# A change to a kernel

A Trainium2 kernel in raw Bass for eight cores. Each change is traced through the code before it is run; then its result is given, and at the end why.

## The inputs

From the reference program:

~~~python
kernel_name = 'mk_adj_preln_d1_adj_r2_b5b278'
_drawn_inputs = setup_inputs
def setup_inputs(seed: int=0):
    np.random.seed(seed)
    _w = jnp.asarray
    def _rec_inputs():
        import jax
        import jax.numpy as jnp
        _gk = jax.random.key(seed)
        x = -0.0001538 + 1 * jax.random.normal(jax.random.fold_in(_gk, 1), (8, 1024, 384), jnp.float32)
        _a = jax.random.bernoulli(jax.random.fold_in(_gk, 2), 0.00195312, (8, 1024, 1024))
        _af = _a.astype(jnp.float32)
        _af = _af * jax.random.uniform(jax.random.fold_in(_gk, 3), (8, 1024, 1024), jnp.float32, 0.05, 0.999992)
        adj = _af
        return (x, adj)
    x, adj = _rec_inputs()
    def _L0_gnn_setup():
        import jax, jax.numpy as jnp
        import numpy as np
        B, N, D, H = (8, 512, 384, 12)
        HD = D // H
        def _split_heads(x):
            b, n, _ = x.shape
            return x.reshape(b, n, H, HD).transpose(0, 2, 1, 3)
        key = jax.random.key(seed)
        ks = jax.random.split(key, 10)
        input_graph = jax.random.normal(ks[0], (B, N, D), dtype=jnp.float32)
        u = jax.random.uniform(ks[1], (B, N, N), dtype=jnp.float32)
        keep = jax.random.uniform(ks[2], (B, N, N)) < 0.15
        adj = jnp.where(keep, u, 0.0)
        s = 1.0 / np.sqrt(D)
        Wq = jax.random.normal(ks[3], (D, D), dtype=jnp.float32) * s
        bq = jnp.zeros((D,), dtype=jnp.float32)
        Wk = jax.random.normal(ks[4], (D, D), dtype=jnp.float32) * s
        bk = jnp.zeros((D,), dtype=jnp.float32)
        Wv = jax.random.normal(ks[5], (D, D), dtype=jnp.float32) * s
        bv = jnp.zeros((D,), dtype=jnp.float32)
        beta = jnp.asarray(0.1, dtype=jnp.float32)
        return {'input_graph': input_graph, 'adj': adj, 'Wq': Wq, 'bq': bq, 'Wk': Wk, 'bk': bk, 'Wv': Wv, 'bv': bv, 'beta': beta}
    _L0_gnn_all = _L0_gnn_setup()
    _L0_gnn_in = {k: v for k, v in _L0_gnn_all.items() if k in ('Wq', 'bq', 'Wk', 'bk', 'Wv', 'bv', 'beta')}
    del _L0_gnn_all
    return {'x': x, 'adj': adj, 'L0_gnn_Wq': _L0_gnn_in['Wq'], 'L0_gnn_bq': _L0_gnn_in['bq'], 'L0_gnn_Wk': _L0_gnn_in['Wk'], 'L0_gnn_bk': _L0_gnn_in['bk'], 'L0_gnn_Wv': _L0_gnn_in['Wv'], 'L0_gnn_bv': _L0_gnn_in['bv'], 'L0_gnn_beta': _L0_gnn_in['beta']}
def setup_inputs(seed=0):
    import zlib
    import numpy as np
    out = dict(_drawn_inputs(seed))
    spreads = {'L0_gnn_bq': (0.0, 0.776), 'L0_gnn_bk': (0.0, 0.8), 'L0_gnn_bv': (0.0, 0.1)}
    factors = {}
    for name, (base, spread) in spreads.items():
        noise = np.random.default_rng([zlib.crc32(name.encode()), seed]).standard_normal(out[name].shape)
        drawn = base * np.exp(spread * noise) if base else spread * noise
        out[name] = jnp.asarray(drawn.astype(out[name].dtype))
    for name, factor in factors.items():
        out[name] = (out[name] * factor).astype(out[name].dtype)
    return out
~~~

## The kernel

This version passes the check below. Parts that the changes do not touch are left out, as marked.

~~~python
import math
from contextlib import ExitStack
import concourse.bass as bass
from concourse import mybir
B, N, D, H = 8, 1024, 384, 12
HD = D // H
P = 128
NT = N // P
KC = D // P
GH = P // HD
NG = H // GH
CW = 512
NHALF = N // CW
TPH = CW // P
EPS = 1e-5
SCALE = 1.0 / math.sqrt(HD)
MASKED = 9.0e15
BIG = 3.0e38
TERMS = ((0, 0), (1, 0), (0, 1))
SK = len(TERMS) * HD
PAIR = 2
PAIRS = NT // PAIR
S_SLOTS = 2
P_SLOTS = 4
T_SLOTS = 2 * GH
UNITS = H * NT
PAIR_UNITS = PAIR * H
GROUP_UNITS = PAIR * GH
GROUPS = UNITS // GROUP_UNITS
BLOCKS = 2 * KC * NHALF
K_BLOCKS = KC * NHALF
LAST_UNITS = UNITS - GROUP_UNITS
ROUND = 4
ROUNDS = UNITS // ROUND
WEIGH_FROM = 3
T_BANKS = 3
K0, K1, Q0, Q1 = range(4)
BLOCK_ORDER = ((K0, 0), (Q0, 0), (K0, 1), (Q0, 1), (K1, 0), (K1, 1), (K0, 2), (K1, 2), (Q0, 2),
               (Q1, 0), (Q1, 1), (Q1, 2))
FIRST_OF_HALF1 = BLOCK_ORDER.index((K1, 0))
TURN_DURING = BLOCK_ORDER.index((Q0, 1))
LOW_LAST = (0, 2, 1)
FIRST_TILES = 2
W_PIECES = ((0, 1), (1, KC))
ADD_FROM = (0, 1, 2, 4, 5, GROUPS - 1)
LATE_V = 2
EARLY_BLOCKS = BLOCKS - KC
STD_TILES = ((0, 2), (2, TPH), (TPH, NT))
WARM_UP = 12
WARM_AFTER = (0, 7)
X_TILES = ((0, 1), (1, 2), (2, 3), (3, TPH), (TPH, 6), (6, NT))
DMA = 16
STACKED = DMA * len(TERMS)
DVE_MASKS = 2
def piece(c):
    return 0 if c == 0 else 1
def unit(u):
    pair, r = divmod(u, PAIR_UNITS)
    h, s = divmod(r, PAIR)
    if u >= LAST_UNITS:
        s, j = divmod(u - LAST_UNITS, GH)
        h = H - GH + j
    return PAIR * pair + s, h, s
def turned_to(u):
    t, h, s = unit(u)
    return (t // PAIR * H + h) % T_SLOTS, s
def visit(q):
    w = q - WEIGH_FROM
    return divmod(w, 2) if 0 <= w < 2 * (GROUPS - 1) else None
def finished(q):
    n, half = divmod(q - WEIGH_FROM, 2)
    return n if half == 1 and 0 <= n < GROUPS - 1 else None
def turned_order():
    order = []
    def turn(u, half):
        if 0 <= u < UNITS:
            order.append((u, half))
# ... lines 78 to 90 left out
    banks, last, here = {}, {}, {}
# ... lines 92 to 94 left out
        here[b] = turned
    return banks, last
T_BANK, T_BEFORE = turned_order()
def gnn_layer_kernel(nc, x, adj, Wq, bq, Wk, bk, Wv, bv, beta, out):
    fp32, f32r = mybir.dt.float32, mybir.dt.float32r
    ALU, ACT = mybir.AluOpType, mybir.ActivationFunctionType
    x_t = x.rearrange("(t p) d -> p t d", p=P)
    ctx = ExitStack()
    with ctx:
        def sb(name, shape, where=ctx):
            return where.enter_context(nc.sbuf_tensor(name, shape, fp32))
        def bank(name, banks=1):
            return ctx.enter_context(nc.psum_tensor(name, [P, banks, CW], fp32))
        def sem(name):
            return ctx.enter_context(nc.semaphore(name))
        ident = sb("ident", [P, P])
# ... lines 111 to 116 left out
        veps, rstd, expo = (sb(n, [P, NT]) for n in ("veps", "rstd", "expo"))
        v = sb("v", [P, NT, D])
        adj_t = sb("adj_t", [P, N])
        mask = [sb(f"mask{i}", [P, N]) for i in range(2 * PAIR)]
        adj_early = mask[DVE_MASKS:2 * DVE_MASKS]
        nmax = [sb(f"nmax{i}", [P, PAIR, H]) for i in range(2)]
        rsum = [sb(f"rsum{i}", [P, PAIR, H]) for i in range(2)]
        rinv = [sb(f"rinv{i}", [P, GH, PAIR]) for i in range(2)]
        r_block = [sb(f"r_block{i}", [P, GH, PAIR]) for i in range(2)]
        oT = sb("oT", [P, PAIR, P])
        x_last = sb("x_last", [P, PAIR, P])
        o_sb = [sb(f"o_sb{i}", [P, PAIR, P]) for i in range(2)]
        x_res = [sb(f"x_res{i}", [P, PAIR * GH, HD]) for i in range(2)]
        xb = sb("xb", [P, NT, D])
        ks = sb("ks", [SK, H, N])
        with ExitStack() as early:
            w_raw = [sb(f"w_raw{i}", [P, KC, D], early) for i in range(3)]
        qs = sb("qs", [SK, H, CW])
        with ExitStack() as early:
# ... lines 136 to 149 left out
        def stage(s, c, part):
            return k_stage[c][:, part, CW * s:CW * (s + 1)] if s < Q0 else q_stage[:, c, part]
        def h_half(part, i, half):
            return (hT0, hT1)[half][:, part, i]
        def h_tile(part, t):
            return (hT0, hT1)[t // TPH][:, part, :, t % TPH]
        ps_s = bank("ps_s", 2 * S_SLOTS)
        ps_t = [bank(f"ps_t{i}") for i in range(T_BANKS)]
        ps_o = bank("ps_o")
        ps_h = (*ps_t, ps_o)
        ps_v = (ps_o, ps_t[2])
        def kq_bank(m):
            return ps_s[:, m % 4] if m < EARLY_BLOCKS else ps_o[:, 0]
# ... lines 163 to 193 left out
        exp_done = sem("exp_done")
        t_done = [sem(f"t_done{i}") for i in range(2)]
        pt_moved = [sem(f"pt_moved{i}") for i in range(2)]
        pv_done = sem("pv_done")
        ri_done = sem("ri_done")
        r_ld = sem("r_ld")
        o_done, o_scaled = sem("o_done"), sem("o_scaled")
        res_done = sem("res_done")
        last_pv_done, last_o_moved = sem("last_pv_done"), sem("last_o_moved")
        last_ot_done, last_ri_done = sem("last_ot_done"), sem("last_ri_done")
        last_o_done, last_res_done = sem("last_o_done"), sem("last_res_done")
        xr_ld, xl_ld = sem("xr_ld"), sem("xl_ld")
        out_st = sem("out_st")
        block = ctx.enter_context(nc.Block())
        def stack_q0(queue, c, j):
            for g, (_, b) in enumerate(TERMS):
                queue.dma_start(qs[HD * g:HD * (g + 1), GH * c + j, :],
                                stage(Q0, c, b)[HD * j:HD * (j + 1)]).then_inc(st_q0[c][j], DMA)
        @block.sync
        def _(sp):
            def load_x(i):
                tiles = slice(*X_TILES[i])
                sp.dma_start(xb[:, tiles, :], x_t[:, tiles, :]).then_inc(x_ld[i], DMA)
            def load_w(i, src, ld, n):
                cols = slice(P * W_PIECES[n][0], P * W_PIECES[n][1])
                sp.dma_start(w_raw[i][:, :, cols], src.rearrange("(c p) n -> p c n", p=P)[:, :, cols]).then_inc(ld, DMA)
            for i in range(4):
                load_x(i)
            load_w(0, Wk, wk_ld[0], 0)
            load_w(1, Wq, wq_ld[0], 0)
            for i, src in enumerate((bk, bq)):
                sp.dma_start(b_rows[KC * i:KC * (i + 1), :], src.rearrange("(c p) -> c p", p=P)).then_inc(b_ld, DMA)
            load_x(4)
            load_x(5)
            load_w(0, Wk, wk_ld[1], 1)
            load_w(1, Wq, wq_ld[1], 1)
            sp.dma_start(w_raw[2][:], Wv.rearrange("(c p) n -> p c n", p=P)).then_inc(wv_ld, DMA)
            sp.dma_start(nbeta[:], beta.rearrange("(o n) -> o n", o=1).to_broadcast([P, 1])).then_inc(beta_ld, DMA)
            for t in range(DVE_MASKS):
                sp.dma_start(adj_early[t][:], adj[P * t:P * (t + 1), :]).then_inc(adj_early_ld, DMA)
            sp.dma_start(b_v[:], bv.rearrange("(o n) -> o n", o=1).to_broadcast([P, D])).then_inc(bv_ld, DMA)
            def stack_k(c, j):
                for g, (a, _) in enumerate(TERMS):
                    sp.dma_start(ks[HD * g:HD * (g + 1), GH * c + j, :],
                                 k_stage[c][HD * j:HD * (j + 1), a]).then_inc(st_k[c][j], DMA)
            for c in range(KC):
                sp.wait_ge(kq_lo, BLOCK_ORDER.index((K1, c)) + 1)
                for j in range(GH):
                    stack_k(c, j)
            sp.wait_ge(kq_lo, BLOCK_ORDER.index((Q0, KC - 1)) + 1)
            for j in range(GH):
                stack_q0(sp, KC - 1, j)
            def stack_q1(j):
                for g, (_, b) in enumerate(TERMS):
                    sp.dma_start(qs[HD * g:HD * (g + 1), j::GH, :],
                                 q_stage[HD * j:HD * (j + 1), :, b]).then_inc(st_q1[j], DMA)
            def rows(a, pair):
                return a[PAIR * P * pair:PAIR * P * (pair + 1), :]
            def by_block(a, n, j):
                pair, g = divmod(n, NG)
                return rows(a, pair).rearrange("(b r) (g j d) -> g j r b d", r=HD, j=GH, d=HD)[g, j]
            def load_x_res(n):
                if n >= 2:
                    sp.wait_ge(out_st, DMA * GH * (n - 1))
                for j in range(GH):
                    sp.dma_start(x_res[n % 2][HD * j:HD * (j + 1)], by_block(x, n, j)).then_inc(xr_ld, DMA)
            def relay_sums(n):
                sp.wait_ge(ri_done, n + 1)
                if n >= 2:
                    sp.wait_ge(res_done, n - 1)
                for j in range(GH):
                    for b in range(GH):
                        sp.dma_start(r_block[n % 2][HD * j:HD * (j + 1), b],
                                     rinv[n % 2][HD * b:HD * (b + 1), j]).then_inc(r_ld, DMA)
            load_x_res(0)
            load_x_res(1)
            sp.dma_start(x_last[:], rows(x, PAIRS - 1).rearrange("(s p) d -> p s d", p=P)[:, :, D - P:D]).then_inc(xl_ld, DMA)
            for n in range(GROUPS - 1):
                relay_sums(n)
                if n == NG:
                    for j in range(GH):
                        sp.wait_ge(qk_done, PAIR_UNITS + PAIR * (H - GH + j + 1))
                        if j == 0:
                            sp.wait_ge(late_lo, KC)
                        stack_q1(j)
                sp.wait_ge(res_done, n + 1)
                for j in range(GH):
                    sp.dma_start(by_block(out, n, j), x_res[n % 2][HD * j:HD * (j + 1)]).then_inc(out_st, DMA)
                if n + 2 < GROUPS - 1:
                    load_x_res(n + 2)
            for s in range(PAIR):
                sp.wait_ge(last_res_done, s + 1)
                sp.dma_start(rows(out, PAIRS - 1)[P * s:P * (s + 1), D - P:D], x_last[:, s]).then_inc(out_st, DMA)
            sp.wait_ge(out_st, DMA * (GH * (GROUPS - 1) + PAIR))
        @block.gpsimd
        def _(pool):
            nc.gpsimd.memset(ident[:], 0.0).then_inc(c_set, 1)
            nc.gpsimd.memset(expo[:], -0.5).then_inc(c_set, 1)
            pool.wait_ge(c_set, 2)
            nc.gpsimd.affine_select(out=ident[:], in_=ident[:], compare_op=ALU.not_equal, fill=1.0, base=0,
                                    pattern=[[-1, P]], channel_multiplier=1).then_inc(c_set, 1)
            def load_adj(t):
                pool.dma_start(adj_t[:], adj[P * t:P * (t + 1), :]).then_inc(adj_ld, DMA)
            def invert_std(i):
                part = slice(*STD_TILES[i])
                pool.wait_ge(ve_done, i + 1)
                nc.gpsimd.tensor_tensor(rstd[:, part], veps[:, part], expo[:, part], ALU.pow).then_inc(rstd_done, 1)
            invert_std(0)
            invert_std(1)
            invert_std(2)
            pool.wait_ge(wk_hi, len(W_PIECES))
            pool.wait_ge(xn_done, NT)
            cols = slice(P * (KC - 1), P * KC)
            nc.gpsimd.tensor_tensor(wk[:, 1, :, cols].bitcast(f32r), w_raw[0][:, :, cols], wk[:, 0, :, cols],
                                    ALU.subtract).then_inc(wk_last_lo, 1)
            load_adj(DVE_MASKS)
            for c in range(KC - 1):
                pool.wait_ge(kq_lo, BLOCK_ORDER.index((Q0, c)) + 1)
                if c == 0:
                    pool.wait_ge(wk_lo, KC - 1)
                    pool.wait_ge(wk_last_lo, 1)
                    pool.wait_ge(wq_lo, KC)
                else:
                    pool.wait_ge(wv_lo, 1)
                for j in range(GH):
                    stack_q0(pool, c, j)
            def add_x(n):
                pair, g = divmod(n, NG)
                o = o_sb[n % 2][:].rearrange("p s (b d) -> p s b d", d=HD)
                pool.wait_ge(o_done, n + 1)
                pool.wait_ge(r_ld, DMA * GH * GH * (n + 1))
                nc.gpsimd.tensor_tensor(o, o, r_block[n % 2][:].rearrange("p b s -> p s b").unsqueeze(3).to_broadcast([P, PAIR, GH, HD]),
                                        ALU.mult).then_inc(o_scaled, 1)
                pool.wait_ge(o_scaled, n + 1)
                pool.wait_ge(xr_ld, DMA * GH * (n + 1))
                cols = x_res[n % 2][:].rearrange("p b d -> p (b d)")
                nc.gpsimd.tensor_tensor(cols, o_sb[n % 2][:].rearrange("p s n -> p (s n)"), cols, ALU.add).then_inc(res_done, 1)
            def finish_late():
                pool.wait_ge(bv_ld, DMA)
                for t in range(NT - LATE_V, NT):
                    pool.wait_ge(v_copied, t - (NT - LATE_V) + 1)
                    nc.gpsimd.tensor_tensor(v[:, t, :], v[:, t, :], b_v[:], ALU.add).then_inc(v_biased, 1)
                for m in range(EARLY_BLOCKS, BLOCKS):
                    s, c = BLOCK_ORDER[m]
                    high, low = stage(s, c, 0), stage(s, c, 1)
                    pool.wait_ge(late_full, m - EARLY_BLOCKS + 1)
                    nc.gpsimd.tensor_copy(high.bitcast(f32r), low).then_inc(late_hi, 1)
                    pool.wait_ge(late_hi, m - EARLY_BLOCKS + 1)
                    nc.gpsimd.tensor_tensor(low.bitcast(f32r), low, high, ALU.subtract).then_inc(late_lo, 1)
            pool.wait_ge(m_done, DVE_MASKS)
            for t in range(DVE_MASKS, NT):
                m = mask[t % (2 * PAIR)]
                pool.wait_ge(adj_ld, DMA * (t - DVE_MASKS + 1))
                if t >= 2 * PAIR:
                    pool.wait_ge(max_done, PAIR_UNITS * (t // PAIR - 1))
                nc.gpsimd.tensor_scalar(m[:], adj_t[:], 0.0, MASKED, ALU.is_le, ALU.mult).then_inc(m_part, 1)
                nc.gpsimd.tensor_scalar(adj_t[:], adj_t[:], nbeta[:, 0:1], None, ALU.mult).then_inc(m_part, 1)
                pool.wait_ge(m_part, 2 * (t - DVE_MASKS) + 2)
                nc.gpsimd.tensor_tensor(m[:], m[:], adj_t[:], ALU.add).then_inc(m_done, 1)
                if t + 1 < NT:
                    pool.wait_ge(m_done, t + 1)
                    load_adj(t + 1)
                if t == DVE_MASKS:
                    finish_late()
                if t + 1 >= 2 * PAIR:
                    for n in range(ADD_FROM[t + 1 - 2 * PAIR], ADD_FROM[t + 2 - 2 * PAIR]):
                        add_x(n)
        @block.scalar
        def _(act):
            def split_wk(n):
                cols = slice(P * W_PIECES[n][0], P * W_PIECES[n][1])
                act.wait_ge(wk_ld[n], DMA)
                nc.scalar.copy(wk[:, 0, :, cols].bitcast(f32r), w_raw[0][:, :, cols]).then_inc(wk_hi, 1)
            def split_wq(n):
                cols = slice(P * W_PIECES[n][0], P * W_PIECES[n][1])
                act.wait_ge(wq_ld[n], DMA)
                nc.scalar.activation(wq[:, 0, :, cols].bitcast(f32r), w_raw[1][:, :, cols], ACT.Copy,
                                     scale=-SCALE).then_inc(wq_hi, 1)
            def split_h(t):
                act.wait_ge(ht_mm, t + 1)
                nc.scalar.activation(h_tile(0, t).bitcast(f32r),
                                     ps_h[t % 4][:, 0, 0:D].rearrange("p (c n) -> p c n", c=KC),
                                     ACT.Relu).then_inc(h_hi, 1)
            def stage_high(m):
                s, c = BLOCK_ORDER[m]
                act.wait_ge(kq_mm, m + 1)
                if m == 0:
                    act.wait_ge(b_moved, 2)
                nc.scalar.activation(stage(s, c, 0).bitcast(f32r), kq_bank(m), ACT.Identity,
                                     bias=(b_k if s < Q0 else nbq)[:, c:c + 1]).then_inc(kq_hi, 1)
# ... lines 384 to 394 left out
            for t in range(TPH, NT):
                split_h(t)
            act.wait_ge(wv_ld, DMA)
            nc.scalar.copy(wv[:, 0].bitcast(f32r), w_raw[2][:]).then_inc(wv_hi, 1)
            for m in range(3, EARLY_BLOCKS):
                stage_high(m)
            def copy_v(t):
                act.wait_ge(v_mm, t + 1)
                nc.scalar.copy(v[:, t, :], ps_v[t % 2][:, 0, 0:D]).then_inc(v_copied, 1)
            def stage_full(m):
                s, c = BLOCK_ORDER[m]
                act.wait_ge(kq_mm, m + 1)
                for j in range(GH):
                    act.wait_ge(st_q0[c][j], STACKED)
                nc.scalar.activation(stage(s, c, 1), kq_bank(m), ACT.Identity,
                                     bias=nbq[:, c:c + 1]).then_inc(late_full, 1)
            def exponentials(u):
                t, h, s = unit(u)
                pair = t // PAIR
                act.wait_ge(max_done, u + 1)
                if u % PAIR_UNITS == 0 and pair >= 2:
                    act.wait_ge(ri_done, NG * (pair - 1))
                p = prob[u % P_SLOTS]
                nc.scalar.activation(p[:], p[:], ACT.Exp, bias=nmax[pair % 2][:, s, h:h + 1], scale=-1.0,
                                     accum_out=rsum[pair % 2][:, s, h:h + 1]).then_inc(exp_done, 1)
            def move_pt(u, half):
                act.wait_ge(t_done[half], u + 1)
                if u >= 2 * GROUP_UNITS:
                    act.wait_ge(pv_done, u // GROUP_UNITS - 1)
                if u in (4, 8):
                    for j in range(GH):
                        act.wait_ge(st_k[u // 4][j], STACKED)
                slot, s = turned_to(u)
                nc.scalar.copy(pT[slot][:, TPH * half:TPH * (half + 1), s],
                               ps_t[T_BANK[u, half]][:, 0].rearrange("p (k n) -> p k n", k=TPH)).then_inc(pt_moved[half], 1)
            def move_last_o(s):
                act.wait_ge(last_pv_done, s + 1)
                nc.scalar.copy(oT[:, s], ps_s[:, s, 0:P]).then_inc(last_o_moved, 1)
            def move(u):
                if u >= 0:
                    move_pt(u, 1)
            for q in range(ROUNDS):
                u = ROUND * q
                exponentials(u)
# ... lines 439 to 456 left out
        def _(dve):
            def statistics(t):
                for i, (first, _) in enumerate(X_TILES):
                    if t == first:
                        dve.wait_ge(x_ld[i], DMA)
                nc.vector.bn_stats(stats[:, t, :], xb[:, t, :]).then_inc(bn_done, 1)
            def moments(i):
                tiles, part = range(*STD_TILES[i]), slice(*STD_TILES[i])
                for t in tiles:
                    dve.wait_ge(bn_done, t + 1)
                    nc.vector.bn_aggr(mv[:, t, :], stats[:, t, :]).then_inc(mv_done, 1)
                dve.wait_ge(mv_done, part.stop)
                nc.vector.tensor_scalar(veps[:, part], mv[:, part, 1], EPS, None, ALU.add).then_inc(ve_done, 1)
            def normalise(t):
                for i, (first, _) in enumerate(STD_TILES):
                    if t == first:
                        dve.wait_ge(rstd_done, i + 1)
                nc.vector.tensor_scalar(xb[:, t, :], xb[:, t, :], mv[:, t, 0:1], rstd[:, t:t + 1],
                                        ALU.subtract, ALU.mult).then_inc(xn_done, 1)
            def split_h(t):
                dve.wait_ge(h_hi, t + 1)
                nc.vector.scalar_tensor_tensor(h_tile(1, t).bitcast(f32r),
                                               ps_h[t % 4][:, 0, 0:D].rearrange("p (c n) -> p c n", c=KC), 0.0,
                                               h_tile(0, t), ALU.max, ALU.subtract).then_inc(h_lo, 1)
            def stage_low(m):
                s, c = BLOCK_ORDER[m]
                dve.wait_ge(kq_hi, m + 1)
                nc.vector.scalar_tensor_tensor(stage(s, c, 1).bitcast(f32r), kq_bank(m),
                                               (b_k if s < Q0 else nbq)[:, c:c + 1], stage(s, c, 0),
                                               ALU.add, ALU.subtract).then_inc(kq_lo, 1)
            def split_wk(c):
                cols = slice(P * c, P * (c + 1))
                dve.wait_ge(wk_hi, piece(c) + 1)
                nc.vector.tensor_tensor(wk[:, 1, :, cols].bitcast(f32r), w_raw[0][:, :, cols], wk[:, 0, :, cols],
                                        ALU.subtract).then_inc(wk_lo, 1)
            def split_wq(c):
                cols = slice(P * c, P * (c + 1))
                dve.wait_ge(wq_hi, piece(c) + 1)
                nc.vector.scalar_tensor_tensor(wq[:, 1, :, cols].bitcast(f32r), w_raw[1][:, :, cols], -SCALE,
                                               wq[:, 0, :, cols], ALU.mult, ALU.subtract).then_inc(wq_lo, 1)
            def move_v(t):
                dve.wait_ge(v_mm, t + 1)
                nc.vector.tensor_tensor(v[:, t, :], ps_v[t % 2][:, 0, 0:D], b_v[:], ALU.add).then_inc(v_ev, 1)
            def make_mask(t):
                if t == 0:
                    dve.wait_ge(adj_early_ld, DMA * DVE_MASKS)
                nc.vector.tensor_scalar(mask[t][:], adj_early[t][:], 0.0, MASKED, ALU.is_le, ALU.mult).then_inc(m_set, 1)
                dve.wait_ge(m_set, t + 1)
                nc.vector.scalar_tensor_tensor(mask[t][:], adj_early[t][:], nbeta[:, 0:1], mask[t][:],
                                               ALU.mult, ALU.add).then_inc(m_done, 1)
# ... lines 507 to 541 left out
            dve.wait_ge(wv_hi, 1)
            nc.vector.tensor_tensor(wv[:, 1].bitcast(f32r), w_raw[2][:], wv[:, 0], ALU.subtract).then_inc(wv_lo, 1)
            dve.wait_ge(beta_ld, DMA)
            nc.vector.tensor_scalar(nbeta[:], nbeta[:], -1.0, None, ALU.mult).then_inc(c_neg, 1)
            dve.wait_ge(c_neg, 1)
            for m in range(5, EARLY_BLOCKS):
# ... lines 548 to 553 left out
            def masked_max(u):
                t, h, s = unit(u)
                dve.wait_ge(qk_done, u + 1)
                if u >= P_SLOTS:
                    dve.wait_ge(t_done[1], u - P_SLOTS + 1)
                if h == 0:
                    dve.wait_ge(m_done, t + 1)
                b = 2 * (u % S_SLOTS)
                nc.vector.tensor_tensor_reduce(
                    out=prob[u % P_SLOTS][:], in0=ps_s[:, b:b + 2, :],
                    in1=mask[t % (2 * PAIR)][:].rearrange("p (a n) -> p a n", a=2), scale=1.0, scalar=BIG,
                    op0=ALU.add, op1=ALU.min, accum_out=nmax[t // PAIR % 2][:, s, h:h + 1]).then_inc(max_done, 1)
            def move_pt(u, half):
                dve.wait_ge(t_done[half], u + 1)
                if u >= 2 * GROUP_UNITS:
                    dve.wait_ge(pv_done, u // GROUP_UNITS - 1)
                if u in (4, 8):
                    for j in range(GH):
                        dve.wait_ge(st_k[u // 4][j], STACKED)
                slot, s = turned_to(u)
                nc.vector.tensor_copy(pT[slot][:, TPH * half:TPH * (half + 1), s],
                                      ps_t[T_BANK[u, half]][:, 0].rearrange("p (k n) -> p k n", k=TPH)).then_inc(pt_moved[half], 1)
            def invert_sums(n):
                pair, g = divmod(n, NG)
                dve.wait_ge(exp_done, GROUP_UNITS * (n + 1))
                if n >= 2:
                    dve.wait_ge(r_ld, DMA * GH * GH * (n - 1))
                nc.vector.reciprocal(rinv[n % 2][:].rearrange("p h s -> p s h"), rsum[pair % 2][:, :, GH * g:GH * (g + 1)]).then_inc(ri_done, 1)
            def turn_blocks(n):
                dve.wait_ge(pv_done, n + 1)
                if n >= 2:
                    dve.wait_ge(res_done, n - 1)
                nc.vector.transpose(o_sb[n % 2][:].rearrange("p s n -> p (s n)"), ps_o[:, 0, 0:PAIR * P]).then_inc(o_done, 1)
            def invert_last_sums(s):
                dve.wait_ge(exp_done, LAST_UNITS + GH * (s + 1))
                if s == 0:
                    dve.wait_ge(r_ld, DMA * GH * GH * (GROUPS - 2))
                nc.vector.reciprocal(rinv[(GROUPS - 1) % 2][:, :, s], rsum[(PAIRS - 1) % 2][:, s, H - GH:H]).then_inc(last_ri_done, 1)
            def divide_last(s):
                dve.wait_ge(last_ri_done, s + 1)
                dve.wait_ge(last_ot_done, s + 1)
                if s == 0:
                    dve.wait_ge(res_done, GROUPS - 2)
                nc.vector.tensor_tensor(o_sb[(GROUPS - 1) % 2][:, s].rearrange("p (h d) -> p h d", h=GH),
                                        ps_s[:, 2 + s, 0:P].rearrange("p (h d) -> p h d", d=HD),
                                        rinv[(GROUPS - 1) % 2][:, :, s].unsqueeze(2).to_broadcast([P, GH, HD]),
                                        ALU.mult).then_inc(last_o_done, 1)
            def add_last_x(s):
                dve.wait_ge(last_o_done, s + 1)
                if s == 0:
                    dve.wait_ge(xl_ld, DMA)
                nc.vector.tensor_tensor(x_last[:, s], o_sb[(GROUPS - 1) % 2][:, s], x_last[:, s], ALU.add).then_inc(last_res_done, 1)
            def move(u):
                if u >= 0:
                    move_pt(u, 0)
            for q in range(ROUNDS):
                u = ROUND * q
                masked_max(u)
                masked_max(u + 1)
                move(u - 2)
                move(u - 1)
                masked_max(u + 2)
                move(u)
                masked_max(u + 3)
                move(u + 1)
                n = finished(q + 1)
                if n is not None:
                    invert_sums(n)
                n = finished(q)
                if n is not None:
                    turn_blocks(n)
            turn_blocks(GROUPS - 2)
            move(UNITS - 2)
            invert_last_sums(0)
            move(UNITS - 1)
            invert_last_sums(1)
            for s in range(PAIR):
                divide_last(s)
                add_last_x(s)
        @block.tensor
        def _(pe):
            pe.wait_ge(c_set, 3)
            def warm(times):
                for _ in range(times):
                    nc.tensor.matmul(ps_s[:, 1, 0:P], ident[:], ident[:], start=True, stop=True)
            def turn_h(t):
                pe.wait_ge(xn_done, t + 1)
                if t >= 4:
                    pe.wait_ge(h_lo, t - 3)
                for c in range(KC):
                    last = nc.tensor.transpose(ps_h[t % 4][:, 0, P * c:P * (c + 1)],
                                               xb[:, t, P * c:P * (c + 1)], ident[:])
                last.then_inc(ht_mm, 1)
            def order_of_terms(m):
                return LOW_LAST if m < FIRST_OF_HALF1 else tuple(range(len(TERMS)))
# ... lines 649 to 676 left out
            def project_first(n, tiles):
                a, b = TERMS[n]
                pe.wait_ge(wk_lo if a else wk_hi, 1)
                pe.wait_ge(h_lo if b else h_hi, tiles.stop)
                for i in range(KC):
                    last = nc.tensor.matmul(ps_s[:, 0, P * tiles.start:P * tiles.stop], wk[:, a, i, 0:P].bitcast(f32r),
                                            hT0[:, b, i, tiles.start:tiles.stop].bitcast(f32r),
                                            start=(n == i == 0), stop=(n == LOW_LAST[-1] and i == KC - 1))
                if n == LOW_LAST[-1] and tiles.stop == TPH:
                    last.then_inc(kq_mm, 1)
            def turn_biases():
                pe.wait_ge(b_ld, 2 * DMA)
                nc.tensor.transpose(ps_s[:, 3, 0:2 * KC], b_rows[:], ident[0:2 * KC, 0:2 * KC]).then_inc(b_mm, 1)
            def project_v(t):
                if t == 0:
                    pe.wait_ge(wv_lo, 1)
                if t >= 2:
                    pe.wait_ge(v_ev, t - 1)
                for n, (a, b) in enumerate(TERMS):
                    for i in range(KC):
                        last = nc.tensor.matmul(ps_v[t % 2][:, 0, 0:D], h_tile(a, t)[:, i].bitcast(f32r),
                                                wv[:, b, i].bitcast(f32r),
                                                start=(n == i == 0), stop=(n == len(TERMS) - 1 and i == KC - 1))
                last.then_inc(v_mm, 1)
# ... lines 701 to 719 left out
            def wait_bank(turned):
                last = T_BEFORE[turned]
                if last is None:
                    if T_BANK[turned] == 2:
                        pe.wait_ge(v_copied, LATE_V)
                else:
                    pe.wait_ge(pt_moved[last[1]], last[0] + 1)
            def turn_probs(u, half):
                if half == 0:
                    pe.wait_ge(exp_done, u + 1)
                wait_bank((u, half))
                for k in range(TPH):
                    cols = slice(CW * half + P * k, CW * half + P * (k + 1))
                    last = nc.tensor.transpose(ps_t[T_BANK[u, half]][:, 0, P * k:P * (k + 1)], prob[u % P_SLOTS][:, cols], ident[:])
                last.then_inc(t_done[half], 1)
            def weigh_values(n, half):
                g = n % NG
                pe.wait_ge(pt_moved[half], GROUP_UNITS * (n + 1))
                if half == 0:
                    if n >= 1:
                        pe.wait_ge(o_done, n)
                    else:
                        pe.wait_ge(late_full, KC)
                        pe.wait_ge(v_ev, NT - LATE_V)
                        pe.wait_ge(v_biased, LATE_V)
                for k in range(TPH * half, TPH * (half + 1)):
                    for j in range(GH):
                        h = GH * g + j
                        last = nc.tensor.matmul(ps_o[HD * j:HD * (j + 1), 0, 0:PAIR * P], v[:, k, HD * h:HD * (h + 1)],
                                                pT[(GH * n + j) % T_SLOTS][:, k], start=(k == 0), stop=(k == NT - 1))
                if half == 1:
                    last.then_inc(pv_done, 1)
            def weigh_last_values(s):
                pe.wait_ge(max_done, UNITS - 1)
                for k in range(NT):
                    if k % TPH == 0:
                        pe.wait_ge(pt_moved[k // TPH], LAST_UNITS + GH * (s + 1))
                    for j in range(GH):
                        h = H - GH + j
                        last = nc.tensor.matmul(ps_s[HD * j:HD * (j + 1), s, 0:P], v[:, k, HD * h:HD * (h + 1)],
                                                pT[turned_to(LAST_UNITS + j)[0]][:, k, s], start=(k == 0), stop=(k == NT - 1))
                last.then_inc(last_pv_done, 1)
            def turn_last_output(s):
                pe.wait_ge(last_o_moved, s + 1)
                pe.wait_ge(max_done, UNITS)
                nc.tensor.transpose(ps_s[:, 2 + s, 0:P], oT[:, s], ident[:]).then_inc(last_ot_done, 1)
            warm(WARM_UP)
            for t in range(FIRST_TILES):
                turn_h(t)
                warm(WARM_AFTER[t])
            for n in LOW_LAST[:-1]:
                project_first(n, slice(0, FIRST_TILES))
# ... lines 772 to 789 left out
            def turn(u, half):
                if u >= 0:
                    turn_probs(u, half)
# ... lines 793 to 818 left out
                turn(u, 1)
            turn(UNITS - 3, 0)
            turn(UNITS - 3, 1)
            weigh_values(GROUPS - 2, 1)
            turn(UNITS - 2, 0)
            turn(UNITS - 2, 1)
            turn(UNITS - 1, 0)
            turn(UNITS - 1, 1)
            weigh_last_values(0)
            weigh_last_values(1)
            turn_last_output(0)
            turn_last_output(1)
BATCHED = ("x", "adj")
SHARED = ("L0_gnn_Wq", "L0_gnn_bq", "L0_gnn_Wk", "L0_gnn_bk", "L0_gnn_Wv", "L0_gnn_bv", "L0_gnn_beta")
def kernel(**inputs):
# ... lines 834 to 838 left out
    for name in BATCHED + SHARED:
# ... lines 840 to 843 left out
        args.append(nc.dram_tensor(f"in_{name}", one.shape, mybir.dt.from_np(one.dtype), kind="ExternalInput").ap())
    args.append(nc.dram_tensor("out", (N, D), mybir.dt.float32, kind="ExternalOutput").ap())
# ... lines 846 to 849 left out
~~~

## The check

Each version is built for the chip and then run in the instruction-level simulator with its race detector on. The run must end, and the outputs must be finite and agree with the reference within bounds. A version can fail by a data race, a semaphore race, a deadlock, NaN or inf, wrong values, a read of memory that it has not written, or a refusal by the build. The simulator fills memory that was never written with NaN and refuses most reads of bytes that still belong to an earlier tile. The race detector takes semaphore waits and drains, with what follows from them, as order. Queue order serves between TensorE's matmuls and transposes, except in the row-tile case below; on another engine it does not order a compute instruction's write after an earlier compute instruction's read, whatever the distance. It also counts as data races, when nothing orders them, two engines on one PSUM bank and 32-partition quadrant, reads included; two matmuls from different row tiles of one tiling mode into one bank and quadrant; and two Pool instructions in which different Q7 cores both read or both write the same 16 partitions, the cores being counted from each operand's start partition. A wait on an engine's compute instruction covers its earlier compute instructions. Most reads of SBUF or PSUM bytes last written under another tensor's name are refused, padding included.

## Change 1, to the kernel above

~~~diff
--- before.py
+++ after.py
@@ -33,6 +33,9 @@
 ROUND = 4
 ROUNDS = UNITS // ROUND
 WEIGH_FROM = 3
+BLOCKED = GROUPS - 2
+BATCHES = ((0, NG), (NG, 2 * NG), (2 * NG, 3 * NG), (3 * NG, BLOCKED))
+RELAYED = 16 * GH * GH
 T_BANKS = 3
 K0, K1, Q0, Q1 = range(4)
 BLOCK_ORDER = ((K0, 0), (Q0, 0), (K0, 1), (Q0, 1), (K1, 0), (K1, 1), (K0, 2), (K1, 2), (Q0, 2),
@@ -42,7 +45,7 @@
 LOW_LAST = (0, 2, 1)
 FIRST_TILES = 2
 W_PIECES = ((0, 1), (1, KC))
-ADD_FROM = (0, 1, 2, 4, 5, GROUPS - 1)
+ADD_FROM = (0, 0, 0, 0, 1, len(BATCHES))
 LATE_V = 2
 EARLY_BLOCKS = BLOCKS - KC
 STD_TILES = ((0, 2), (2, TPH), (TPH, NT))
@@ -120,13 +123,13 @@
         mask = [sb(f"mask{i}", [P, N]) for i in range(2 * PAIR)]
         adj_early = mask[DVE_MASKS:2 * DVE_MASKS]
         nmax = [sb(f"nmax{i}", [P, PAIR, H]) for i in range(2)]
-        rsum = [sb(f"rsum{i}", [P, PAIR, H]) for i in range(2)]
-        rinv = [sb(f"rinv{i}", [P, GH, PAIR]) for i in range(2)]
-        r_block = [sb(f"r_block{i}", [P, GH, PAIR]) for i in range(2)]
-        oT = sb("oT", [P, PAIR, P])
-        x_last = sb("x_last", [P, PAIR, P])
-        o_sb = [sb(f"o_sb{i}", [P, PAIR, P]) for i in range(2)]
-        x_res = [sb(f"x_res{i}", [P, PAIR * GH, HD]) for i in range(2)]
+        rsum = [sb(f"rsum{i}", [P, GH, NG, PAIR]) for i in range(2)]
+        rinv = sb("rinv", [P, GH, NG, PAIR])
+        r_block = sb("r_block", [P, GH, NG, PAIR])
+        oT = [sb(f"oT{i}", [P, PAIR, P]) for i in range(2)]
+        o_sb = sb("o_sb", [P, NG, PAIR * P])
+        x_res = sb("x_res", [P, NG, PAIR * GH, HD])
+        x_last = x_res[:, BLOCKED % NG:].rearrange("p s b d -> p s (b d)")
         xb = sb("xb", [P, NT, D])
         ks = sb("ks", [SK, H, N])
         with ExitStack() as early:
@@ -198,10 +201,12 @@
         ri_done = sem("ri_done")
         r_ld = sem("r_ld")
         o_done, o_scaled = sem("o_done"), sem("o_scaled")
+        o_moved, ot_done, o_divided = sem("o_moved"), sem("ot_done"), sem("o_divided")
+        x_added = sem("x_added")
         res_done = sem("res_done")
         last_pv_done, last_o_moved = sem("last_pv_done"), sem("last_o_moved")
         last_ot_done, last_ri_done = sem("last_ot_done"), sem("last_ri_done")
-        last_o_done, last_res_done = sem("last_o_done"), sem("last_res_done")
+        last_res_done = sem("last_res_done")
         xr_ld, xl_ld = sem("xr_ld"), sem("xl_ld")
         out_st = sem("out_st")
         block = ctx.enter_context(nc.Block())
@@ -252,39 +257,47 @@
             def by_block(a, n, j):
                 pair, g = divmod(n, NG)
                 return rows(a, pair).rearrange("(b r) (g j d) -> g j r b d", r=HD, j=GH, d=HD)[g, j]
-            def load_x_res(n):
-                if n >= 2:
-                    sp.wait_ge(out_st, DMA * GH * (n - 1))
-                for j in range(GH):
-                    sp.dma_start(x_res[n % 2][HD * j:HD * (j + 1)], by_block(x, n, j)).then_inc(xr_ld, DMA)
-            def relay_sums(n):
-                sp.wait_ge(ri_done, n + 1)
-                if n >= 2:
-                    sp.wait_ge(res_done, n - 1)
+            def last_cols(a, first, count):
+                cols = slice(first, first + count)
+                return rows(a, PAIRS - 1).rearrange("(s p) d -> p s d", p=P)[:, :, cols]
+            def load_x_res(i):
+                if i > 0:
+                    sp.wait_ge(out_st, DMA * GH * BATCHES[i - 1][1])
+                for n in range(*BATCHES[i]):
+                    for j in range(GH):
+                        sp.dma_start(x_res[HD * j:HD * (j + 1), n % NG], by_block(x, n, j)).then_inc(xr_ld, DMA)
+            def relay_sums(i):
+                here = slice(0, BATCHES[i][1] - BATCHES[i][0])
+                sp.wait_ge(ri_done, i + 1)
+                if i > 0:
+                    sp.wait_ge(o_scaled, BATCHES[i - 1][1])
                 for j in range(GH):
                     for b in range(GH):
-                        sp.dma_start(r_block[n % 2][HD * j:HD * (j + 1), b],
-                                     rinv[n % 2][HD * b:HD * (b + 1), j]).then_inc(r_ld, DMA)
-            load_x_res(0)
-            load_x_res(1)
-            sp.dma_start(x_last[:], rows(x, PAIRS - 1).rearrange("(s p) d -> p s d", p=P)[:, :, D - P:D]).then_inc(xl_ld, DMA)
-            for n in range(GROUPS - 1):
-                relay_sums(n)
-                if n == NG:
+                        sp.dma_start(r_block[HD * j:HD * (j + 1), b, here],
+                                     rinv[HD * b:HD * (b + 1), j, here]).then_inc(r_ld, DMA)
+            def store(i):
+                sp.wait_ge(res_done, i + 1)
+                for n in range(*BATCHES[i]):
+                    for j in range(GH):
+                        sp.dma_start(by_block(out, n, j), x_res[HD * j:HD * (j + 1), n % NG]).then_inc(out_st, DMA)
+            for i in range(len(BATCHES)):
+                load_x_res(i)
+                if i == PAIRS - 1:
+                    sp.dma_start(x_last, last_cols(x, D - 2 * P, 2 * P)).then_inc(xl_ld, DMA)
+                if i == 1:
                     for j in range(GH):
                         sp.wait_ge(qk_done, PAIR_UNITS + PAIR * (H - GH + j + 1))
                         if j == 0:
                             sp.wait_ge(late_lo, KC)
                         stack_q1(j)
-                sp.wait_ge(res_done, n + 1)
-                for j in range(GH):
-                    sp.dma_start(by_block(out, n, j), x_res[n % 2][HD * j:HD * (j + 1)]).then_inc(out_st, DMA)
-                if n + 2 < GROUPS - 1:
-                    load_x_res(n + 2)
+                relay_sums(i)
+                store(i)
+            sp.wait_ge(x_added, 1)
+            sp.dma_start(last_cols(out, D - 2 * P, P), x_last[:, :, 0:P]).then_inc(out_st, DMA)
             for s in range(PAIR):
-                sp.wait_ge(last_res_done, s + 1)
-                sp.dma_start(rows(out, PAIRS - 1)[P * s:P * (s + 1), D - P:D], x_last[:, s]).then_inc(out_st, DMA)
-            sp.wait_ge(out_st, DMA * (GH * (GROUPS - 1) + PAIR))
+                sp.wait_ge(last_res_done, GH * (s + 1))
+                sp.dma_start(last_cols(out, D - P, P)[:, s], x_last[:, s, P:2 * P]).then_inc(out_st, DMA)
+            sp.wait_ge(out_st, DMA * (GH * BLOCKED + 1 + PAIR))
         @block.gpsimd
         def _(pool):
             nc.gpsimd.memset(ident[:], 0.0).then_inc(c_set, 1)
@@ -317,17 +330,23 @@
                     pool.wait_ge(wv_lo, 1)
                 for j in range(GH):
                     stack_q0(pool, c, j)
-            def add_x(n):
-                pair, g = divmod(n, NG)
-                o = o_sb[n % 2][:].rearrange("p s (b d) -> p s b d", d=HD)
-                pool.wait_ge(o_done, n + 1)
-                pool.wait_ge(r_ld, DMA * GH * GH * (n + 1))
-                nc.gpsimd.tensor_tensor(o, o, r_block[n % 2][:].rearrange("p b s -> p s b").unsqueeze(3).to_broadcast([P, PAIR, GH, HD]),
-                                        ALU.mult).then_inc(o_scaled, 1)
-                pool.wait_ge(o_scaled, n + 1)
-                pool.wait_ge(xr_ld, DMA * GH * (n + 1))
-                cols = x_res[n % 2][:].rearrange("p b d -> p (b d)")
-                nc.gpsimd.tensor_tensor(cols, o_sb[n % 2][:].rearrange("p s n -> p (s n)"), cols, ALU.add).then_inc(res_done, 1)
+            def add_x(i):
+                first, stop = BATCHES[i]
+                pool.wait_ge(r_ld, RELAYED * (i + 1))
+                for n in range(first, stop):
+                    o = o_sb[:, n % NG].rearrange("p (s b d) -> p s b d", s=PAIR, d=HD)
+                    pool.wait_ge(o_done, n + 1)
+                    nc.gpsimd.tensor_tensor(o, o, r_block[:, :, n % NG].rearrange("p b s -> p s b").unsqueeze(3).to_broadcast([P, PAIR, GH, HD]),
+                                            ALU.mult).then_inc(o_scaled, 1)
+                pool.wait_ge(o_scaled, stop)
+                pool.wait_ge(xr_ld, DMA * GH * stop)
+                cols = x_res[:, 0:stop - first].rearrange("p g b d -> p g (b d)")
+                nc.gpsimd.tensor_tensor(cols, o_sb[:, 0:stop - first], cols, ALU.add).then_inc(res_done, 1)
+            def add_last_x():
+                pool.wait_ge(o_divided, 1)
+                pool.wait_ge(xl_ld, DMA)
+                cols = x_last[:, :, 0:P]
+                nc.gpsimd.tensor_tensor(cols, o_sb[:, BLOCKED % NG].rearrange("p (s n) -> p s n", s=PAIR), cols, ALU.add).then_inc(x_added, 1)
             def finish_late():
                 pool.wait_ge(bv_ld, DMA)
                 for t in range(NT - LATE_V, NT):
@@ -356,8 +375,9 @@
                 if t == DVE_MASKS:
                     finish_late()
                 if t + 1 >= 2 * PAIR:
-                    for n in range(ADD_FROM[t + 1 - 2 * PAIR], ADD_FROM[t + 2 - 2 * PAIR]):
-                        add_x(n)
+                    for i in range(ADD_FROM[t + 1 - 2 * PAIR], ADD_FROM[t + 2 - 2 * PAIR]):
+                        add_x(i)
+            add_last_x()
         @block.scalar
         def _(act):
             def split_wk(n):
@@ -413,10 +433,10 @@
                 pair = t // PAIR
                 act.wait_ge(max_done, u + 1)
                 if u % PAIR_UNITS == 0 and pair >= 2:
-                    act.wait_ge(ri_done, NG * (pair - 1))
+                    act.wait_ge(ri_done, pair - 1)
                 p = prob[u % P_SLOTS]
                 nc.scalar.activation(p[:], p[:], ACT.Exp, bias=nmax[pair % 2][:, s, h:h + 1], scale=-1.0,
-                                     accum_out=rsum[pair % 2][:, s, h:h + 1]).then_inc(exp_done, 1)
+                                     accum_out=rsum[pair % 2][:, h % GH, h // GH, s:s + 1]).then_inc(exp_done, 1)
             def move_pt(u, half):
                 act.wait_ge(t_done[half], u + 1)
                 if u >= 2 * GROUP_UNITS:
@@ -429,7 +449,7 @@
                                ps_t[T_BANK[u, half]][:, 0].rearrange("p (k n) -> p k n", k=TPH)).then_inc(pt_moved[half], 1)
             def move_last_o(s):
                 act.wait_ge(last_pv_done, s + 1)
-                nc.scalar.copy(oT[:, s], ps_s[:, s, 0:P]).then_inc(last_o_moved, 1)
+                nc.scalar.copy(oT[1][:, s], ps_s[:, s, 0:P]).then_inc(last_o_moved, 1)
             def move(u):
                 if u >= 0:
                     move_pt(u, 1)
@@ -573,36 +593,42 @@
                 slot, s = turned_to(u)
                 nc.vector.tensor_copy(pT[slot][:, TPH * half:TPH * (half + 1), s],
                                       ps_t[T_BANK[u, half]][:, 0].rearrange("p (k n) -> p k n", k=TPH)).then_inc(pt_moved[half], 1)
-            def invert_sums(n):
-                pair, g = divmod(n, NG)
-                dve.wait_ge(exp_done, GROUP_UNITS * (n + 1))
-                if n >= 2:
-                    dve.wait_ge(r_ld, DMA * GH * GH * (n - 1))
-                nc.vector.reciprocal(rinv[n % 2][:].rearrange("p h s -> p s h"), rsum[pair % 2][:, :, GH * g:GH * (g + 1)]).then_inc(ri_done, 1)
+            def invert_sums(i):
+                first, stop = BATCHES[i]
+                here = slice(0, stop - first)
+                dve.wait_ge(exp_done, GROUP_UNITS * stop)
+                if i > 0:
+                    dve.wait_ge(r_ld, RELAYED * i)
+                nc.vector.reciprocal(rinv[:, :, here], rsum[first // NG % 2][:, :, here]).then_inc(ri_done, 1)
             def turn_blocks(n):
                 dve.wait_ge(pv_done, n + 1)
-                if n >= 2:
-                    dve.wait_ge(res_done, n - 1)
-                nc.vector.transpose(o_sb[n % 2][:].rearrange("p s n -> p (s n)"), ps_o[:, 0, 0:PAIR * P]).then_inc(o_done, 1)
-            def invert_last_sums(s):
-                dve.wait_ge(exp_done, LAST_UNITS + GH * (s + 1))
-                if s == 0:
-                    dve.wait_ge(r_ld, DMA * GH * GH * (GROUPS - 2))
-                nc.vector.reciprocal(rinv[(GROUPS - 1) % 2][:, :, s], rsum[(PAIRS - 1) % 2][:, s, H - GH:H]).then_inc(last_ri_done, 1)
+                if n >= NG:
+                    dve.wait_ge(res_done, n // NG)
+                nc.vector.transpose(o_sb[:, n % NG], ps_o[:, 0, 0:PAIR * P]).then_inc(o_done, 1)
+            def move_o():
+                dve.wait_ge(pv_done, GROUPS - 1)
+                nc.vector.tensor_copy(oT[0][:], ps_o[:, 0, 0:PAIR * P].rearrange("p (s n) -> p s n", s=PAIR)).then_inc(o_moved, 1)
+            def invert_last_sums(g):
+                dve.wait_ge(exp_done, UNITS)
+                nc.vector.reciprocal(rinv[:, :, g:NG], rsum[(PAIRS - 1) % 2][:, :, g:NG]).then_inc(last_ri_done, 1)
+            def divide():
+                g = BLOCKED % NG
+                dve.wait_ge(last_ri_done, 1)
+                dve.wait_ge(ot_done, 1)
+                dve.wait_ge(res_done, PAIRS - 1)
+                nc.vector.tensor_tensor(o_sb[:, g].rearrange("p (s h d) -> p s h d", s=PAIR, d=HD),
+                                        ps_o[:, 0, PAIR * P:].rearrange("p (s h d) -> p s h d", s=PAIR, d=HD),
+                                        rinv[:, :, g].rearrange("p h s -> p s h").unsqueeze(3).to_broadcast([P, PAIR, GH, HD]),
+                                        ALU.mult).then_inc(o_divided, 1)
             def divide_last(s):
-                dve.wait_ge(last_ri_done, s + 1)
+                dve.wait_ge(last_ri_done, 1)
                 dve.wait_ge(last_ot_done, s + 1)
                 if s == 0:
-                    dve.wait_ge(res_done, GROUPS - 2)
-                nc.vector.tensor_tensor(o_sb[(GROUPS - 1) % 2][:, s].rearrange("p (h d) -> p h d", h=GH),
-                                        ps_s[:, 2 + s, 0:P].rearrange("p (h d) -> p h d", d=HD),
-                                        rinv[(GROUPS - 1) % 2][:, :, s].unsqueeze(2).to_broadcast([P, GH, HD]),
-                                        ALU.mult).then_inc(last_o_done, 1)
-            def add_last_x(s):
-                dve.wait_ge(last_o_done, s + 1)
-                if s == 0:
                     dve.wait_ge(xl_ld, DMA)
-                nc.vector.tensor_tensor(x_last[:, s], o_sb[(GROUPS - 1) % 2][:, s], x_last[:, s], ALU.add).then_inc(last_res_done, 1)
+                for j in range(GH):
+                    cols = x_last[:, s, P + HD * j:P + HD * (j + 1)]
+                    nc.vector.scalar_tensor_tensor(cols, ps_s[:, 2 + s, HD * j:HD * (j + 1)], rinv[:, j, NG - 1, s:s + 1], cols,
+                                                   ALU.mult, ALU.add).then_inc(last_res_done, 1)
             def move(u):
                 if u >= 0:
                     move_pt(u, 0)
@@ -616,20 +642,19 @@
                 move(u)
                 masked_max(u + 3)
                 move(u + 1)
-                n = finished(q + 1)
-                if n is not None:
-                    invert_sums(n)
                 n = finished(q)
                 if n is not None:
                     turn_blocks(n)
-            turn_blocks(GROUPS - 2)
+                for i, (_, stop) in enumerate(BATCHES):
+                    if finished(q + 1) == stop - 1:
+                        invert_sums(i)
+            move_o()
             move(UNITS - 2)
-            invert_last_sums(0)
             move(UNITS - 1)
-            invert_last_sums(1)
+            invert_last_sums(BLOCKED % NG)
+            divide()
             for s in range(PAIR):
                 divide_last(s)
-                add_last_x(s)
         @block.tensor
         def _(pe):
             pe.wait_ge(c_set, 3)
@@ -762,7 +787,12 @@
             def turn_last_output(s):
                 pe.wait_ge(last_o_moved, s + 1)
                 pe.wait_ge(max_done, UNITS)
-                nc.tensor.transpose(ps_s[:, 2 + s, 0:P], oT[:, s], ident[:]).then_inc(last_ot_done, 1)
+                nc.tensor.transpose(ps_s[:, 2 + s, 0:P], oT[1][:, s], ident[:]).then_inc(last_ot_done, 1)
+            def turn_output():
+                pe.wait_ge(o_moved, 1)
+                for s in range(PAIR):
+                    last = nc.tensor.transpose(ps_o[:, 0, P * (PAIR + s):P * (PAIR + s + 1)], oT[0][:, s], ident[:])
+                last.then_inc(ot_done, 1)
             warm(WARM_UP)
             for t in range(FIRST_TILES):
                 turn_h(t)
@@ -822,6 +852,7 @@
             weigh_values(GROUPS - 2, 1)
             turn(UNITS - 2, 0)
             turn(UNITS - 2, 1)
+            turn_output()
             turn(UNITS - 1, 0)
             turn(UNITS - 1, 1)
             weigh_last_values(0)
~~~

### Trace

1. Hunks in order.
   - Constants: `BLOCKED`, `BATCHES`, `RELAYED` are new, and `ADD_FROM` becomes `(0, 0, 0, 0, 1, len(BATCHES))`.
   - Buffers: `rsum` is reshaped; `rinv`, `r_block`, `o_sb` and `x_res` become single buffers with NG slots; `oT` becomes two; `x_last` becomes a view of `x_res`.
   - Semaphores: `o_moved`, `ot_done`, `o_divided`, `x_added` added; `last_o_done` removed.
   - SP: loads, relays and stores go by batch; `stack_q1` moves; the tail stores change.
   - Pool: `add_x(i)` by batch, and a new `add_last_x`.
   - ACT: `ri_done` threshold, `accum_out` index, `oT[1]`.
   - DVE: `invert_sums(i)`, `turn_blocks` wait, `move_o`, `divide`, `divide_last`, and the round order.
   - PE: `turn_output` into `ps_o` columns 256 to 511.

2. Constants. UNITS = 12·8 = 96, GROUP_UNITS = 8, GROUPS = 12, NG = 3, PAIRS = 4, PAIR_UNITS = 24. So BLOCKED = 10, BATCHES = ((0,3),(3,6),(6,9),(9,10)), and RELAYED = 16·16 = 256, which equals 16 DMAs of 16 per batch. The counts agree.

3. Buffers. Is `x_last` a legal view? `x_res[:, 1:]` is [P, 2, 8, 32], rearranged to [P, 2, 256]: slots 1 and 2. Batch 3 holds only n = 9, in slot 0, so there is no overlap. The new load follows `load_x_res(3)`, whose `out_st` wait of 16·4·9 covers every earlier store from slots 1 and 2. That closes it.
   Space: `o_sb` grows by 1024 bytes, `x_res` by 1024, `oT` by 1024, `x_last` frees 1024, and the small arrays add 64. Growth is about 2 KiB; the total cannot be formed because allocations are left out.

4. Relay. `r_block[HD*j:HD*(j+1), b, here]` and `rinv[HD*b:HD*(b+1), j, here]` are both [32, 3, 2], or [32, 1, 2] for the last batch. `invert_sums(i)` rewrites `rinv` only after `r_ld` reaches 256·i, the full count of every relay issued so far. `r_block` is rewritten after `o_scaled` reaches the previous stop. Both reuses are ordered.

5. `rsum` reuse. ACT at u = 48 waits `ri_done` 1, and at u = 72 waits 2. `finished(q + 1) == stop - 1` gives `invert_sums(0)` at q = 7 and `invert_sums(1)` at q = 13, before rounds 12 and 18. On DVE's side these inversions stand early enough. The `accum_out` index `[h % GH, h // GH, s]` matches the [GH, NG, PAIR] layout.

6. `o_sb` reuse in `turn_blocks`. The new lines are `if n >= NG: dve.wait_ge(res_done, n // NG)`. For n = 0, 1, 2 there is no wait; n = 3, 4, 5 need `res_done` ≥ 1; n = 6 to 8 need 2; n = 9 needs 3. The buffer side is protected, since slot 0 is next written after batch 0's add. The question is when each add is issued.

7. When DVE meets it. `finished(q)` is `divmod(q - 3, 2)` with half 1: q = 4 gives n = 0, q = 6 gives 1, q = 8 gives 2, q = 10 gives 3. So `turn_blocks(3)` stands at the end of round 10, where u = 40. By then DVE has issued `masked_max` for units 0 to 43, and `max_done` can be at most 44. `masked_max(44)` is the first line of round 11, behind this wait in DVE's own program.

8. When Pool increments `res_done`. The only increment is at the end of `add_x(i)`. `add_x` is called inside the mask loop by `range(ADD_FROM[t + 1 - 4], ADD_FROM[t + 2 - 4])`:
   - t = 3: range(0, 0)
   - t = 4: range(0, 0)
   - t = 5: range(0, 0)
   - t = 6: range(0, 1), hence `add_x(0)`
   - t = 7: range(1, 4)

   So the first `add_x` comes at the end of iteration t = 6, after that iteration's mask work.

9. What iteration t = 6 needs. `if t >= 2 * PAIR: pool.wait_ge(max_done, PAIR_UNITS * (t // PAIR - 1))`. For t = 4 and 5 this is 24. For t = 6 it is 24·(3 − 1) = 48. Pool therefore stops at `max_done` ≥ 48 before it can reach `add_x(0)`.

10. Closing the ring, with a check for an escape. DVE at the end of round 10 waits `res_done` ≥ 1 with `max_done` at 44. Pool at t = 6 waits `max_done` ≥ 48 with `res_done` at 0. Does any other line increment either? `max_done` comes only from `masked_max`, and `res_done` only from `add_x`; the other printed engines have neither increment, and the DVE round loop and Pool's loop are printed whole. Each sequencer takes its program in order, so neither wait can be passed over. This holds on every schedule. The old list did `add_x(0)` at t = 3 and `add_x(1)` at t = 4, before any wait for 48; that slack is gone.

11. Can something stop DVE earlier and change the class? Its earlier steps are `turn_blocks(0..2)`, unguarded by `res_done`, and `invert_sums(0)` at q = 7, which needs only `exp_done` 24. SP meanwhile runs `relay_sums(0)` and then waits in `store(0)` for `res_done` 1, so it is held by the same ring. `stack_q1` now sits behind `store(0)`, which is a second dependence of units from 48 on upon `add_x(0)`, though the ring closes before that.

12. Remaining places, briefly.
   - `turn_output` writes `ps_o` columns 256 to 511 after `o_moved`; `move_o`, the last DVE reader of `ps_o` before it, carries that increment. `divide` waits `ot_done`.
   - `divide` writes `o_sb` slot 1 after `res_done` 3, which covers batch 2's read.
   - `divide_last` takes one PSUM tensor, an SBUF pointer scalar and one SBUF tensor. The Trainium skill's PSUM page allows at most one tensor input from PSUM, so it is legal. It works on columns 128 to 255, while `add_last_x` on Pool works on 0 to 127 of `x_last`.
   - `last_res_done` is incremented GH times per s, and SP waits `GH * (s + 1)`, which agrees.

   None of these is reached.

13. Weighing. No race or illegal operand was found before round 10, though the left-out allocations keep a space refusal from being excluded entirely. The cycle between `turn_blocks(3)` and Pool's mask 6 is certain from printed lines. The forecast is a deadlock: DVE waiting `res_done` 1 and Pool waiting `max_done` 48, with `max_done` stuck at 44.

Verdict before the run: it deadlocks (chance of passing: 2 in 100).

### Result

The version deadlocked.

~~~text
DeadlockException: Deadlock detected!
simulate(): machine quiescent with 48 timeline(s) still parked — deadlock:
  core 0 I-1381: parked on SemWait { wait: SyncWait { sync_type: semaphore, id: 192, ant_name: Some("res_done"), wait_mode: sem_ge_imm, wait_value: Some(1), wait_reg: None }, receive_overhead_ns: 7 }
  core 0 I-151: parked on SemWait { wait: SyncWait { sync_type: semaphore, id: 192, ant_name: Some("res_done"), wait_mode: sem_ge_imm, wait_value: Some(1), wait_reg: None }, receive_overhead_ns: 0 }
  core 0 I-2816: parked on SemWait { wait: SyncWait { sync_type: semaphore, id: 186, ant_name: Some("o_done"), wait_mode: sem_ge_imm, wait_value: Some(4), wait_reg: None }, receive_overhead_ns: 29 }
[cut]
~~~

## Trying a fix

Steps 7 to 10 found this: `res_done` ≥ 1 parks I-1381 and I-151, and `o_done` ≥ 4 parks I-2816, behind `turn_blocks(3)`; the rest is cut. `add_x(0)` must precede mask 6's wait for 48. Iteration t = 5 also leaves masks 4 and 5 ahead of it.

~~~diff
--- before.py
+++ after.py
@@ -46,5 +46,5 @@
 FIRST_TILES = 2
 W_PIECES = ((0, 1), (1, KC))
-ADD_FROM = (0, 0, 0, 0, 1, len(BATCHES))
+ADD_FROM = (0, 0, 0, 1, 1, len(BATCHES))
 LATE_V = 2
 EARLY_BLOCKS = BLOCKS - KC
~~~

At t = 5 `add_x(0)` needs only `o_done` 3, from round 8, and `r_ld` 256, after `ri_done` 1 from round 7. Both precede round 10's wait. Batches 1 to 3 stay at t = 7, past the wait for 48; their blocks come at rounds 14, 20 and 22, ahead of waits for their sums at rounds 16 and 22. No space is added. A race in the tail, which never ran, or in left-out lines is the remaining risk. Chance of passing: 88 in 100.

The patched version passed the check.

The pass confirms that moving `add_x(0)` to t = 5 removes the ring; it does not cover a chip, on which the patched version was not run. The patch cures the fault and keeps the batches. Besides `o_done` 3 and `r_ld` 256, `add_x(0)` waits for `xr_ld` 192, which does not depend on the ring: SP issues those loads before its first wait of batch 0. The waits at rounds 16 and 22 are for the adds of batches 1 and 2; batch 3's add is awaited only by SP in `store(3)`. By the code, t = 3 or 4 would also open the ring, but with masks 4 and 5, or 5, behind the add.

## Why change 1 failed

The rule comes from the code: a slot's release has to stand in its engine's program ahead of any wait for a count that the engine awaiting the release can reach only afterwards. Before the change, `add_x(0)` to `add_x(3)` stood at t = 3 to 5, ahead of mask 6, and covered the two-buffer waits of `turn_blocks`. The ring is closed by semaphore values alone, so a chip would hang too (not run).

The trace in hindsight. Steps 6 to 10 decided it, above all the pairing of `max_done` 44 with the threshold 48. Recounted, these hold: 96 units, 12 groups, `BLOCKED` 10, 256 per relay, `finished(10)` = 3, and the `ADD_FROM` ranges.

Step 11 placed SP in `store(0)`, which agrees with the second parked wait. Its note on `stack_q1` named a dependence, not a separate fault; the patched version keeps that order. Step 3 left the space total open because allocations are not printed; the version reached the simulator, so no space refusal occurred. Step 12's tail was not reached in the failing run; the patched version passed the simulator with the same tail.

To carry over. When a change batches work so that a slot's release comes later, find the position in the releasing engine's program and compare every wait ahead of it with the highest value the blocked engine can have produced by then.
